# A change to a kernel

A Trainium2 kernel in raw Bass. Each change is traced through the code before it is run; then its result is given, and at the end why.

## The inputs

From the reference program:

~~~python
kernel_name = 'mk_gnn_preln_d2_gnn_r16_192b42'
~~~

The reference program's inputs, by name, type and shape:

~~~text
x: float32 [3125, 256]
src: int32 [100000]
dst: int32 [100000]
edge_attr_64: float32 [100000, 64]
edge_type_16: int32 [100000]
L0_gnn_W1: float32 [320, 256]
L0_gnn_b1: float32 [256]
L0_gnn_W2: float32 [256, 256]
L0_gnn_b2: float32 [256]
L0_gnn_Wg: float32 [320, 256]
L0_gnn_bg: float32 [256]
L0_gnn_gamma: float32 [256]
L0_gnn_beta: float32 [256]
L1_gnn_Wf: float32 [16, 256, 256]
L1_gnn_Wb: float32 [16, 256, 256]
L1_gnn_loop_weight: float32 [256, 256]
L1_gnn_forward_bias: float32 [256]
L1_gnn_backward_bias: float32 [256]
L1_gnn_self_bias: float32 [256]
~~~

## The kernel

This version passes the check below. Parts that the changes do not touch are left out, as marked.

~~~python
import concourse.bass as bass
from concourse import mybir
from contextlib import ExitStack
F32 = mybir.dt.float32
F32R = mybir.dt.float32r
I32 = mybir.dt.int32
ALU = mybir.AluOpType
ACT = mybir.ActivationFunctionType
AX = mybir.AxisListType
RMAX = bass.bass_isa.ReduceOp.max
P = 128
NODES, H, DE, RELS = 3125, 256, 64, 16
EDGES = 100000
NB = -(-NODES // P)
NPAD = NB * P
LAST = NODES - (NB - 1) * P
J = 4
SE = J * P
ST = -(-EDGES // SE)
COLS = ST * J
HK = H // P
AW = H + 2
NQ = RELS
EPS = 1e-5
NW = 15
OB = 6
SI = COLS // 8
S1 = 12
T1 = 2 * SI + NQ // 2 + 1
S2 = SI // 4 + 1
T2 = T1 + 2 * SI + 4
RG = 4
RI = P // RG
RR = COLS // RG
RP = ST // RG
GS = 4
QS = 24
assert ST == GS + QS * NQ // 2 and QS % GS == 0 and QS == NB - 1
assert ST % 2 == 0 and NQ % 2 == 0 and NB % 5 == 0 and (NB - 1) % OB == 0
assert ST % GS == 0 and COLS % RG == 0 and ST % RG == 0 and SI == S1 * (NQ // 2) + 2 == 2 * (S2 + QS)
def gnn_program(nc, x, dst_l, src_l, typ_l, ea_t, W1, b1, W2, b2, Wg, bg, gamma, beta,
                Wrel, Wl, fbias, bbias, sbias, out):
    ptab = nc.dram_tensor("ptab", (NPAD, 2 * H), F32, kind="Internal").ap()
    proj = [nc.dram_tensor(f"proj{d}", (RELS * NPAD, H), F32, kind="Internal").ap() for d in range(2)]
    sorted1 = nc.dram_tensor("sorted1", (P, COLS), F32, kind="Internal").ap()
    sorted2 = nc.dram_tensor("sorted2", (P, COLS), F32, kind="Internal").ap()
    ctx = ExitStack()
    with ctx:
        def sb(name, shape, dt=F32):
            return ctx.enter_context(nc.sbuf_tensor(name, shape, dt))
        def pb(name, shape):
            return ctx.enter_context(nc.psum_tensor(name, shape, F32))
        def sem(name):
            return ctx.enter_context(nc.semaphore(name))
# ... lines 55 to 78 left out
        dst_f = sb("dst_f", [P, COLS])
        src_f = sb("src_f", [P, COLS])
        row_src = sb("row_src", [P, COLS], I32)
# ... lines 82 to 84 left out
        row_dst = sb("row_dst", [P, COLS], I32)
# ... lines 86 to 88 left out
        gslot = sb("gslot", [P, GS, J], I32)
# ... lines 90 to 116 left out
        hT = hr[:, 0:12800].rearrange("p (c k n) -> p c k n", c=2, k=HK)
        wsp = hr[:, 12800:16896].rearrange("p (a c k f) -> p a c k f", a=2, c=2, k=HK)
        slot_iota, slot_base = srt[:, 0:P].bitcast(I32), srt[:, P:P + NB].bitcast(I32)
        onehot2 = [t.rearrange("p (a j n) -> p a j n", j=J, n=P) for t in (fa[:, 8192:8192 + GS * SE], fa[:, 4224:4224 + 3 * SE])]
        PARTS = ((1, 0), (0, 1), (0, 0))
# ... lines 122 to 125 left out
        pslots = [pu[:, 0, :], pu[:, 1, :], pg[:, 0:2, :].rearrange("p j f -> p (j f)"),
                  pg[:, 2:4, :].rearrange("p j f -> p (j f)"), pc[:, 0:2, :].rearrange("p j f -> p (j f)")]
# ... lines 128 to 151 left out
        s_wlo = sem("s_wlo")
# ... lines 153 to 165 left out
        s_in1 = sem("s_in1")
        s_out2 = sem("s_out2")
        s_plan = sem("s_plan")
        s_rows = sem("s_rows")
        s_gath = [[sem(f"s_gath{k}_{h}") for h in range(GS if k else 2)] for k in range(3)]
        s_back = sem("s_back")
        s_ea = [sem(f"s_ea{k}") for k in range(2)]
# ... lines 173 to 187 left out
        s_sagg = sem("s_sagg")
        s_sadd = sem("s_sadd")
        s_done = [None] + [sem(f"s_done{k}") for k in (1, 2)]
        s_rows2 = sem("s_rows2")
        s_xagg = [sem(f"s_xagg{k}") for k in range(3)]
        s_self = sem("s_self")
        s_selfadd = sem("s_selfadd")
# ... lines 195 to 197 left out
        s_pev = [sem(f"s_pev{k}") for k in range(5)]
        s_pst = [sem(f"s_pst{k}") for k in range(5)]
# ... lines 200 to 203 left out
        block = ctx.enter_context(nc.Block())
        def past(s, n):
            return not isinstance(s, int) or s >= n
        def evacuate(eng, copy, q, b):
            n = b % 5
            eng.wait_ge(s_proj, NB * q + b + 1)
            if b >= 5:
                eng.wait_ge(s_pst[n], 16 * (5 * q + b // 5))
            elif past(q, 1):
                eng.wait_ge(s_pst[n], 16 * 5 * q)
            copy(pstage[n].rearrange("p r f -> p (r f)"), pslots[n]).then_inc(s_pev[n], 1)
        def supertiles(eng):
            yield 0, 0, 0
            yield 1, 1, 0
            with eng.Fori(0, ST // 2 - 1) as i:
                yield 2 * i + 2, 0, i + 1
                yield 2 * i + 3, 1, i + 1
        def windows_of(eng, k, s, n):
            _, words = nc.values_load_multi_w_load_instructions(
                win[k][0:1, bass.ds(s, n)], engines=(eng.engine,), min_val=0, max_val=(1 << 24) - 1,
                skip_runtime_bounds_check_because="the program packs them")
            return [(bounded(eng, w & 31), bounded(eng, (w >> 5) & 31), (w >> 10) & 0x3FFF) for w in words]
        def bounded(eng, v):
            return eng.snap(nc.s_assert_within(v, 0, NB - 1, skip_runtime_bounds_check_because="they are blocks' numbers"))
        def quads(eng):
            for n in range(GS):
                yield n, n, 0
            with eng.Fori(1, ST // GS) as i:
                for n in range(GS):
                    yield GS * i + n, n, i
        @block.sync
        def _(sp):
            for t, a in ((dst_i, dst_l), (src_t, src_l), (typ_i, typ_l)):
                sp.dma_start(t[:, :], a).then_inc(s_idx, 16)
# ... lines 238 to 256 left out
            for s, par, pair in supertiles(sp):
                if past(s, 2):
                    sp.wait_ge(s_eal, s - 1)
                for h in range(2):
                    sp.dma_start(ea[h * DE:(h + 1) * DE, par, :],
                                 ea_t[bass.ds(s, 1), :, :].rearrange("o d e -> (o d) e")).then_inc(s_ea[par], 16)
            wv = Wrel.rearrange("(q r) (k p) f -> q p k r f", r=2, p=P)
            pv = [proj[d].rearrange("(q r b p) f -> q p b r f", r=2, b=NB, p=P) for d in range(2)]
            def load_weights(q, par):
                for kk in range(HK):
                    sp.dma_start(wraw[:, par, kk, :, :],
                                 wv[bass.ds(q, 1), :, kk, :, :].rearrange("q p r f -> (q p) r f")).then_inc(s_wrel[par], 16)
            def store_projections(q, d):
                for b in range(NB):
                    n = b % 5
                    sp.wait_ge(s_pev[n], 5 * q + b // 5 + 1)
                    sp.dma_start(pv[d][bass.ds(q - d * (NQ // 2), 1), :, b, :, :].rearrange("q p r f -> (q p) r f"),
                                 pstage[n]).then_inc(s_pst[n], 16)
            def relations(i, d, last=False):
                for u in range(2):
                    q = 2 * i + u
                    store_projections(q, d)
                    if not last:
                        sp.wait_ge(s_wlo, q + 1)
                        load_weights(q + 2, u)
            sp.wait_ge(s_core, ST)
# ... lines 283 to 291 left out
            for g in range(RG):
                sp.dma_start(key[g * RI:(g + 1) * RI, :].rearrange("i (k r) -> i k r", r=RR),
                             sorted1.rearrange("(k i) (g r) -> g i k r", i=RI, r=RR)[g]).then_inc(s_in1, 16)
            with sp.Fori(NQ // 4, NQ // 4 + 2) as i:
                relations(i, 1)
            sp.wait_ge(s_sort, T2)
            sp.dma_start(sorted2, srt[:, :]).then_inc(s_out2, 16)
            sp.wait_ge(s_out2, 16)
# ... lines 300 to 304 left out
                relations(i, 1)
            relations(NQ // 2 - 1, 1, last=True)
            for n in range(5):
                sp.wait_ge(s_pst[n], 16 * 5 * NQ)
            for b in range(0, NB - 1, OB):
                sp.wait_ge(s_final, b + OB)
                sp.dma_start(out[b * P:(b + OB) * P, :].rearrange("(b p) f -> p b f", p=P), res[:, b:b + OB, :]).then_inc(s_out, 16)
# ... lines 312 to 315 left out
        def _(pool):
            nc.gpsimd.iota(slot_iota, pattern=[[1, P]], base=0, channel_multiplier=0)
            nc.gpsimd.iota(slot_base, pattern=[[P, NB]], base=0, channel_multiplier=0)
            nc.gpsimd.memset(ident[:, :], 0.0)
            nc.gpsimd.memset(ones_row[:, :], 1.0).then_inc(s_pool, 1)
            pool.wait_ge(s_pool, 1)
            nc.gpsimd.affine_select(out=ident[:, :], in_=ident[:, :], compare_op=ALU.not_equal, fill=1.0,
                                    base=0, pattern=[[-1, P]], channel_multiplier=1).then_inc(s_memset, 1)
            def reduce_windows(k):
                pool.wait_ge(s_wmm[k], 1)
                nc.gpsimd.partition_all_reduce(wall[k].rearrange("p a s -> p (a s)"),
                                               wred.rearrange("p a s -> p (a s)"), P, RMAX).then_inc(s_wall[k], 1)
            for k in range(3):
                for c, more in ((s_xoh[k], 0), (s_xagg[k], 0), (s_xadd[k], 1)):
                    pool.sem_inc(c, NB + more)
            reduce_windows(0)
            for k in range(2):
                pool.wait_ge(s_tabst[k], 16 * ((NB + 1 - k) // 2))
            pool.wait_ge(s_ready, 1)
            for s, n, rnd in quads(pool):
                if past(s, 2):
                    pool.wait_ge(s_u, s - 1)
                    pool.wait_ge(s_gsum, s - 1)
                pool.wait_ge(s_plan, GS // 2 * rnd + n // 2 + 1)
                pool.sem_inc(s_go, 1)
                for j in range(J):
                    pool.indirect_dma_start(pbuf[:, n % 2, j, :], None, ptab[:, :],
                                            bass.IndirectOffsetOnAxis(ap=slot[:, n, j:j + 1], axis=0)
                                            ).then_inc(s_gath[0][n % 2], 16)
            pool.wait_ge(s_zero[0], 1)
            for k in (1, 2):
                if k == 2:
                    reduce_windows(1)
                for n in range(5):
                    pool.wait_ge(s_pst[n], 16 * 5 * (NQ // 2) * k)
                for s, n, rnd in quads(pool):
                    if past(s, GS):
                        pool.wait_ge(s_done[k], s - GS + 1)
                    elif k == 2:
                        pool.wait_ge(s_done[1], ST)
                    pool.wait_ge(s_rows if k == 1 else s_rows2, GS // 2 * rnd + n // 2 + 1)
                    pool.sem_inc(s_go, 1)
                    for j in range(J):
                        pool.indirect_dma_start(gbuf[:, n, j, 0:H], None, proj[k - 1][:, :],
                                                bass.IndirectOffsetOnAxis(ap=gslot[:, n, j:j + 1], axis=0)
                                                ).then_inc(s_gath[k][n], 16)
        @block.scalar
        def _(act):
            def sqrt_var(k):
                act.wait_ge(s_var[k], 1)
                nc.scalar.activation(rstd[:, :], mv[:, :, 1], ACT.Sqrt, bias=eps_t[:, 0:1]).then_inc(s_std[k], 1)
            def normalise(k, b, src, func):
                if b == 0:
                    act.wait_ge(s_norm[k], 1)
                nc.scalar.activation(acc[:, b, 0:H], src[:, b, 0:H], func, bias=nmr[:, b:b + 1],
                                     scale=rstd[:, b:b + 1]).then_inc(s_h[k], 1)
# ... lines 372 to 379 left out
            def features_high(s, par, pair):
                act.wait_ge(s_ea[par], 32 * (pair + 1))
                if past(s, 2):
                    act.wait_ge(s_u, s - 1)
                    act.wait_ge(s_g, s - 1)
                nc.scalar.copy(eas[:, par, :], ea[:, par, :]).then_inc(s_eah, 1)
            def relu_high(s, par):
                act.wait_ge(s_u, s + 1)
                if past(s, 2):
                    act.wait_ge(s_core, s - 1)
                for k in range(HK):
                    last = nc.scalar.activation(uT[:, par, 0, k, :], pu[:, k, :], ACT.Relu)
                last.then_inc(s_relu, 1)
            def gates(s, par):
                act.wait_ge(s_gsum, s + 1)
                nc.scalar.activation(gate[:, par, :, :], gate[:, par, :, :], ACT.Sigmoid).then_inc(s_gate, 1)
            def messages_high(s, par):
                act.wait_ge(s_msg, s + 1)
                if past(s, 2):
                    act.wait_ge(s_add[0], s - 1)
                nc.scalar.copy(msg[:, par, 0, :, :], gate[:, par, :, :]).then_inc(s_mhi, 1)
            def take_plan(s, n):
                nc.scalar.copy(slot[:, n:n + 2, :].rearrange("p a c -> p (a c)"),
                               src_t[:, bass.ds(J * s, 2 * J)]).then_inc(s_plan, 1)
# ... lines 404 to 427 left out
            def transposed_high(b):
                act.wait_ge(s_tr[1], b + 1)
                nc.scalar.copy(hT[:, 0, :, b * P:(b + 1) * P],
                               pa[:, b % 2, 0:H].rearrange("p (k n) -> p k n", k=HK)).then_inc(s_hhi, 1)
            for b in range(NB):
                normalise(2, b, res, ACT.Relu)
                if b >= 1:
                    transposed_high(b - 1)
            transposed_high(NB - 1)
            def relations(i, next_i, every=False):
                for u in range(2):
                    if next_i is True or u == 0:
                        weights_high(2 * i + u + 1, 1 - u, i + u)
                    for b in range(NB):
                        if every or b % 5 % 2 == 0:
                            evacuate(act, nc.scalar.copy, 2 * i + u, b)
            def weights_high(q, par, half):
                act.wait_ge(s_wrel[par], 16 * HK * (half + 1))
                if past(q, 2):
                    act.wait_ge(s_proj, NB * (q - 1))
                nc.scalar.copy(wsp[:, par, 0, :, :].rearrange("p k f -> p (k f)"),
                               wraw[:, par, :, :, :].rearrange("p k r f -> p (k r f)")).then_inc(s_whi, 1)
            weights_high(0, 0, 0)
            relations(0, True, every=True)
            with act.Fori(1, NQ // 4) as i:
                relations(i, True, every=True)
            with act.Fori(NQ // 4, NQ // 2 - 1) as i:
                relations(i, True)
            relations(NQ // 2 - 1, False)
            def take_rows2(s, n, rnd):
                for h in (n, n + 1):
                    if past(rnd, 1):
                        act.wait_ge(s_gath[2][h], 16 * J * rnd)
                    else:
                        act.wait_ge(s_gath[1][h], 16 * J * (ST // GS))
                nc.scalar.copy(gslot[:, n:n + 2, :].rearrange("p a j -> p (a j)"),
                               row_dst[:, bass.ds(J * s, 2 * J)]).then_inc(s_rows2, 1)
            act.wait_ge(s_wmm[1], 1)
            for n in range(0, GS, 2):
                take_rows2(n, n, 0)
            for b in range(NB):
                act.wait_ge(s_mean, b + 1)
                nc.scalar.copy(acc[:, b, :], iota[:, 0:1].to_broadcast([P, AW])).then_inc(s_zero[1], 1)
            with act.Fori(1, ST // GS) as i:
                for n in range(0, GS, 2):
                    take_rows2(GS * i + n, n, i)
        @block.tensor
        def _(pe):
            def transposes(k, b):
                pe.wait_ge(s_h[2 * k], b + 1)
                if b >= 2:
                    pe.wait_ge(s_hT[k], b - 1)
                for kk in range(HK):
                    last = nc.tensor.transpose(pa[:, b % 2, kk * P:(kk + 1) * P], acc[:, b, kk * P:(kk + 1) * P], ident[:, :])
                last.then_inc(s_tr[k], 1)
            def table(b):
                pe.wait_ge(s_hT[0], b + 1)
                if b >= 2:
                    pe.wait_ge(s_tabc, b - 1)
                for kk in range(HK):
                    nc.tensor.matmul(pu[:, b % 2, :], hTt[:, b % 2, kk, :], wtop[:, kk, :], start=(kk == 0), stop=False)
                nc.tensor.matmul(pu[:, b % 2, :], ones_row[:, :], brow[:, :], start=False, stop=True).then_inc(s_tab, 1)
            def own(b):
                pe.wait_ge(s_hT[1], b + 1)
                if b >= 2:
                    pe.wait_ge(s_selfadd, b - 1)
                for n, (a, c) in enumerate(PARTS):
                    for kk in range(HK):
                        last = nc.tensor.matmul(pu[:, b % 2, 0:H], hT[:, a, kk, b * P:(b + 1) * P], w2s[:, c, kk, :],
                                                start=(n == kk == 0), stop=(n == 2 and kk == HK - 1))
                last.then_inc(s_self, 1)
# ... lines 499 to 562 left out
            def sum_messages(s, par, w):
                sum_edges(0, s, par, [msg[:, par, c, :, :] for c in (1, 0)], (s_mlo, s + 1), H, w)
            def sum_messages_further(par, w):
                sum_further(0, par, [msg[:, par, c, :, :] for c in (1, 0)], H, w)
            def sum_projections(k, s, n, rnd, w):
                sum_edges(k, s, n % 2, [gbuf[:, n, :, :]], (s_gath[k][n], 16 * J * (rnd + 1)), AW, w)
                sum_further(k, n % 2, [gbuf[:, n, :, :]], AW, w)
            def sum_backward(s, n, rnd, w):
                lo, hi, wx = w
                def products2(out, at):
                    for j in range(J):
                        last = nc.tensor.matmul(out[:, 0:AW], onehot2[at // GS][:, at % GS, j, :], gbuf[:, n, j, :],
                                                start=(j == 0), stop=(j == J - 1))
                    return last
# ... lines 577 to 614 left out
                    transposes(1, b + 1)
                own(b)
            pe.wait_ge(s_selfadd, NB)
            def project(q, u, b, d):
                n = b % 5
                if b >= 5 or past(q, 1):
                    pe.wait_ge(s_pev[n], 5 * q + b // 5)
                if d:
                    nc.tensor.matmul(pslots[n].rearrange("p (r f) -> p r f", r=2), ones_k[:, :],
                                     bias_k[:, 1:2, :].to_broadcast([P, 2, H]), start=True, stop=False)
                for m, (a, c) in enumerate(PARTS):
                    for kk in range(HK):
                        last = nc.tensor.matmul(pslots[n], hT[:, a, kk, b * P:(b + 1) * P], wsp[:, u, c, kk, :],
                                                start=(not d and m == 0 and kk == 0), stop=(m == 2 and kk == HK - 1))
                last.then_inc(s_proj, 1)
            def forward_relations(i):
                for u in range(2):
                    pe.wait_ge(s_wlo, 2 * i + u + 1)
                    for b in range(NB):
                        project(2 * i + u, u, b, 0)
            forward_relations(0)
            with pe.Fori(1, NQ // 4) as i:
                forward_relations(i)
            for n, w in enumerate(windows_of(pe, 0, 0, GS)):
                sum_projections(1, n, n, 0, w)
            with pe.Fori(0, NQ // 4) as i:
                for u in range(2):
                    q = 2 * i + NQ // 2 + u
                    pe.wait_ge(s_wlo, q + 1)
                    project(q, u, 0, 1)
                    for m in range(QS):
                        project(q, u, m + 1, 1)
                        t = QS * u + m
                        if m % GS == 0:
                            w = windows_of(pe, 0, 2 * QS * i + GS + t, GS)
                        sum_projections(1, 2 * QS * i + GS + t, m % GS, 2 * QS // GS * i + 1 + t // GS, w[m % GS])
            pe.wait_ge(s_add[1], ST)
            pe.wait_ge(s_win[1], 1)
            for s, n, rnd in quads(pe):
# ... lines 654 to 657 left out
        def _(dve):
            n_link = [0]
            def link(ins):
                n_link[0] += 1
                ins.then_inc(s_dve, 1)
                dve.wait_ge(s_dve, n_link[0])
# ... lines 664 to 685 left out
            def add_own(b):
                dve.wait_ge(s_self, b + 1)
                last = nc.vector.scalar_tensor_tensor(out=res[:, b, :], in0=pu[:, b % 2, 0:H], scalar=2.0,
                                                      in1=res[:, b, :], op0=ALU.mult, op1=ALU.add)
                last.then_inc(s_selfadd, 1)
            def window_extremes(k, blk):
                v = blk.rearrange("p (s j) -> p s j", j=J)
                nc.vector.tensor_reduce(wred[:, 0, :], v, AX.X, ALU.max)
                link(nc.vector.tensor_reduce(wred[:, 1, :], v, AX.X, ALU.min))
                nc.vector.tensor_scalar(wred[:, 1, :], wred[:, 1, :], -1.0, None, ALU.mult).then_inc(s_wmm[k], 1)
# ... lines 696 to 731 left out
            def split(parts, raw):
                link(nc.vector.tensor_copy(parts[0], raw))
                nc.vector.tensor_tensor(parts[1], raw, parts[0], ALU.subtract)
            def split_row(parts, raw):
                link(nc.vector.tensor_copy(parts, raw))
                link(nc.vector.tensor_tensor(raw, raw, parts, ALU.subtract))
                link(nc.vector.tensor_scalar(parts, parts, ident[0:2, 0:1], None, ALU.mult))
                link(nc.vector.scalar_tensor_tensor(out=parts, in0=raw, scalar=ident[0:2, 1:2], in1=parts,
                                                    op0=ALU.mult, op1=ALU.add))
# ... lines 741 to 753 left out
            def add_gathered(s, par, pair):
                dve.wait_ge(s_g, s + 1)
                dve.wait_ge(s_gath[0][par], 16 * J * (pair + 1))
                if past(s, 2):
                    dve.wait_ge(s_mlo, s - 1)
                nc.vector.tensor_tensor(gate[:, par, :, :], pg[:, :, :], pbuf[:, par, :, H:2 * H], ALU.add).then_inc(s_gsum, 1)
            def features_low(s, par):
                dve.wait_ge(s_eah, s + 1)
                low = slice(DE, 2 * DE)
                nc.vector.tensor_tensor(eas[low, par, :], ea[low, par, :], eas[low, par, :], ALU.subtract).then_inc(s_eal, 1)
            def relu_low(s, par):
                dve.wait_ge(s_relu, s + 1)
                nc.vector.scalar_tensor_tensor(out=uT[:, par, 1, :, :], in0=pu[:, :, :], scalar=0.0, in1=uT[:, par, 0, :, :],
                                               op0=ALU.max, op1=ALU.subtract).then_inc(s_ulo, 1)
            def one_hot(k, s, par, keys, w):
                lo, hi, wx = w
                if past(s, 2):
                    dve.wait_ge(s_agg[k], s - 1)
                compare(k, par, lo, s, keys).then_inc(s_oh[k], 1)
            def compare(k, at, b, s, keys):
                nodes = (iota_p if k else iota[:, :]).unsqueeze(1).to_broadcast([P, J, P])
                own_keys = keys[:, bass.ds(J * s, J)].unsqueeze(2).to_broadcast([P, J, P])
                return nc.vector.scalar_tensor_tensor(out=(onehot0, onehot, onehot2[at // GS])[k][:, at % GS, :, :], in0=nodes, scalar=base[:, bass.ds(b, 1)],
                                                      in1=own_keys, op0=ALU.add, op1=ALU.is_equal)
            def messages(s, par):
                dve.wait_ge(s_core, s + 1)
                dve.wait_ge(s_gate, s + 1)
                nc.vector.tensor_tensor(gate[:, par, :, :], gate[:, par, :, :], pc[:, :, :], ALU.mult).then_inc(s_msg, 1)
            def messages_low(s, par):
                dve.wait_ge(s_mhi, s + 1)
                if past(s, 2):
                    dve.wait_ge(s_add[0], s - 1)
                nc.vector.tensor_tensor(msg[:, par, 1, :, :], gate[:, par, :, :], msg[:, par, 0, :, :],
                                        ALU.subtract).then_inc(s_mlo, 1)
            def add_sums(k, s, par, keys, width, w):
                lo, hi, wx = w
                def add_block(b):
                    dve.wait_ge(s_add[k], s + 1)
                    dve.wait_ge(s_xadd[k], wx + b)
                    dve.wait_ge(s_xagg[k], wx + b)
                    t = acc[:, bass.ds(b, 1), 0:width].rearrange("p o f -> p (o f)")
                    nc.vector.tensor_tensor(t, t, pa[:, 1 - par, 0:width], ALU.add).then_inc(s_xadd[k], 1)
                with dve.If(hi > lo):
                    compare(k, 2, bounded(dve, lo + 1), s, keys).then_inc(s_xoh[k], 1)
                dve.wait_ge(s_xadd[k], wx + lo + 1)
                if past(s, 1):
                    dve.wait_ge(s_add[k], s)
                dve.wait_ge(s_agg[k], s + 1)
                t = acc[:, bass.ds(lo, 1), 0:width].rearrange("p o f -> p (o f)")
                nc.vector.tensor_tensor(t, t, pa[:, par, 0:width], ALU.add).then_inc(s_add[k], 1)
                with dve.If(hi > lo):
                    with dve.If(hi > lo + 1):
                        with dve.Fori(lo + 2, hi + 1) as b:
                            add_block(b - 1)
                            compare(k, 2, b, s, keys).then_inc(s_xoh[k], 1)
                    add_block(hi)
                dve.sem_inc(s_done[k], 1)
            def compare2(s, n, w):
                lo, hi, wx = w
                if past(s, GS):
                    dve.wait_ge(s_agg[2], s - GS + 1)
                compare(2, n, lo, s, src_f).then_inc(s_oh[2], 1)
                if past(s, 2):
                    dve.wait_ge(s_sagg, s - 1)
                compare(2, GS + n % 2, bounded(dve, lo + 1), s, src_f).then_inc(s_soh, 1)
            def add2(s, n, w):
                lo, hi, wx = w
                def add(b, sums):
                    t = acc[:, bass.ds(b, 1), :].rearrange("p o f -> p (o f)")
                    return nc.vector.tensor_tensor(t, t, sums[:, 0:AW], ALU.add)
                dve.wait_ge(s_xadd[2], wx + lo + 2)
                if past(s, 1):
                    dve.wait_ge(s_sadd, s)
                dve.wait_ge(s_agg[2], s + 1)
                add(lo, first_sums[n]).then_inc(s_add[2], 1)
                dve.wait_ge(s_add[2], s + 1)
                dve.wait_ge(s_sagg, s + 1)
                add(bounded(dve, lo + 1), second_sums[n % 2]).then_inc(s_sadd, 1)
                with dve.If(hi > lo + 1):
                    with dve.Fori(lo + 2, hi + 1) as b:
                        dve.wait_ge(s_xadd[2], wx + b)
                        compare(2, GS + 2, b, s, src_f).then_inc(s_xoh[2], 1)
                        dve.wait_ge(s_sadd, s + 1)
                        dve.wait_ge(s_xagg[2], wx + b)
                        add(b, further_sums).then_inc(s_xadd[2], 1)
                dve.sem_inc(s_done[2], 1)
# ... lines 840 to 851 left out
                def add_block(b):
                    dve.wait_ge(s_add[0], s + 1)
                    dve.wait_ge(s_xadd[0], wx + b)
                    dve.wait_ge(s_xagg[0], wx + b)
                    t = acc[:, bass.ds(b, 1), 0:H].rearrange("p o f -> p (o f)")
                    nc.vector.tensor_tensor(t, t, pa[:, 1 - par, 0:H], ALU.add).then_inc(s_xadd[0], 1)
# ... lines 858 to 924 left out
            def weights_low(q, par):
                dve.wait_ge(s_whi, q + 1)
                nc.vector.tensor_tensor(wsp[:, par, 1, :, :].rearrange("p k f -> p (k f)"),
                                        wraw[:, par, :, :, :].rearrange("p k r f -> p (k r f)"),
                                        wsp[:, par, 0, :, :].rearrange("p k f -> p (k f)"), ALU.subtract).then_inc(s_wlo, 1)
            def sort_step(before, c):
                if not isinstance(before, int) or before > 0:
                    dve.wait_ge(s_sort, before)
                    dve.sem_inc(s_step, 1)
                top = tops[:, 8 * c:8 * c + 8]
                nc.vector.max(out=top, in_=key[:, :]).then_inc(s_sort, 1)
                dve.wait_ge(s_sort, before + 1)
                dve.sem_inc(s_step, 1)
                nc.vector.match_replace(out=key[:, :], in_to_replace=top, in_values=key[:, :], imm_value=0.0).then_inc(s_sort, 1)
            def keep_sorted(before, it, n):
                if not isinstance(it, int):
                    it = dve.snap(nc.s_assert_within(it, 0, SI - n, skip_runtime_bounds_check_because="the callers see to it"))
                dve.wait_ge(s_sort, before)
                nc.vector.tensor_copy(srt[:, bass.ds(8 * it, 8 * n)], tops[:, 0:8 * n]).then_inc(s_sort, 1)
            def forward_relations(i):
                for u in range(2):
                    weights_low(2 * i + u + 1, 1 - u)
                    before = (2 * S1 + 1) * (2 * i + u)
                    for n in range(S1):
                        sort_step(before + 2 * n, n)
                    keep_sorted(before + 2 * S1, S1 * (2 * i + u), S1)
            def sort_rest():
                rest = SI - S1 * (NQ // 2)
                before = T1 - 2 * rest - 1
                for n in range(rest):
                    sort_step(before + 2 * n, n)
                keep_sorted(before + 2 * rest, SI - rest, rest)
            def sort_region(i, u, half):
                before = T1 + (SI + 2) * i + (2 * S2 + 1) * u
                steps = S2 - u
                if u == half == 0:
                    dve.wait_ge(s_in1, 16 * RG)
                for c in range(2 * half, steps if half == QS // 2 - 1 else 2 * half + 2):
                    sort_step(before + 2 * c, c)
                if half == QS // 2 - 1:
                    keep_sorted(before + 2 * steps, SI // 2 * i + S2 * u, steps)
            weights_low(0, 0)
            forward_relations(0)
            with dve.Fori(1, NQ // 4) as i:
                forward_relations(i)
            sort_rest()
            def take_rows(k, s, n):
                table = row_src[:, :] if k == 1 else row_dst[:, :]
                if not isinstance(s, int):
                    s = dve.snap(nc.s_assert_within(s, 0, ST - 2, skip_runtime_bounds_check_because="an If sees to the last"))
                nc.vector.tensor_copy(gslot[:, n:n + 2, :].rearrange("p a j -> p (a j)"),
                                      table[:, bass.ds(J * s, 2 * J)]).then_inc(s_rows, 1)
            def order_by_source():
                dve.wait_ge(s_back, 16 * RG * (P // RI))
                key_i, blk_i = key[:, :].bitcast(I32), src_blk.bitcast(I32)
                link(nc.vector.tensor_scalar(row_dst[:, :], key_i, 16, 4095, ALU.logical_shift_right, ALU.bitwise_and))
                link(nc.vector.tensor_copy(src_f[:, :], row_dst[:, :]))
                link(nc.vector.tensor_scalar(blk_i, key_i, 23, 31, ALU.logical_shift_right, ALU.bitwise_and))
                link(nc.vector.tensor_copy(src_blk, blk_i))
                link(nc.vector.tensor_scalar(row_dst[:, :], key_i, 65535, None, ALU.bitwise_and))
                window_extremes(1, src_blk)
# ... lines 986 to 993 left out
                for b in range(NB):
                    nc.vector.scalar_tensor_tensor(out=res[:, b, :], in0=acc[:, b, 0:H], scalar=inv[:, b:b + 1],
                                                   in1=res[:, b, :], op0=ALU.mult, op1=ALU.add).then_inc(done, 1)
            take_rows(1, 0, 0)
            take_rows(1, 2, 2)
            w = windows_of(dve, 0, 0, GS)
            one_hot(1, 0, 0, dst_f, w[0])
            for n in range(1, GS):
                one_hot(1, n, n % 2, dst_f, w[n])
                add_sums(1, n - 1, 1 - n % 2, dst_f, AW, w[n - 1])
                if n == 2:
                    take_rows(1, GS, 0)
            with dve.Fori(0, NQ // 4) as i:
                with dve.If(i > NQ // 4 - 2):
                    order_by_source()
                for u in range(2):
                    q = 2 * i + NQ // 2 + u
                    for m in range(QS):
                        s = 2 * QS * i + GS + QS * u + m
                        if m % GS == 0:
                            w = windows_of(dve, 0, s - 1, GS + 1)
                        if m % 2 == 1:
                            with dve.If(i < 2):
                                sort_region(i, u, m // 2)
                        one_hot(1, s, m % 2, dst_f, w[m % GS + 1])
                        add_sums(1, s - 1, 1 - m % 2, dst_f, AW, w[m % GS])
                        if m % 2 == 0 and not (u == 1 and m == QS - 2):
                            take_rows(1, s + 2, (m + 2) % GS)
                        elif m % 2 == 0:
                            with dve.If(i < NQ // 4 - 1):
                                take_rows(1, s + 2, (m + 2) % GS)
                        if (m + 1) % 5 % 2 == 1:
                            evacuate(dve, nc.vector.tensor_copy, q, m + 1)
                        if m == 1 and u == 0:
                            weights_low(q + 1, 1)
                        elif m == 1:
                            with dve.If(i < NQ // 4 - 1):
                                weights_low(q + 1, 0)
            w = windows_of(dve, 0, ST - 1, 1)[0]
            add_sums(1, ST - 1, 1, dst_f, AW, w)
            dve.wait_ge(s_xadd[1], w[2] + w[1] + 1)
# ... lines 1035 to 1039 left out
            dve.wait_ge(s_zero[1], NB)
            def backward_quad(i, last=False):
                w = windows_of(dve, 1, GS * i, GS + (0 if last else 2))
                for n in range(GS):
                    if n + 2 < len(w):
                        compare2(GS * i + n + 2, (n + 2) % GS, w[n + 2])
                    add2(GS * i + n, n, w[n])
                return w
            for n in range(5):
                dve.wait_ge(s_pst[n], 16 * 5 * NQ)
            for n, w in enumerate(windows_of(dve, 1, 0, 2)):
                compare2(n, n, w)
            backward_quad(0)
            with dve.Fori(1, ST // GS - 1) as i:
                backward_quad(i)
            w = backward_quad(ST // GS - 1, last=True)[-1]
            dve.wait_ge(s_xadd[2], w[2] + w[1] + 1)
            dve.wait_ge(s_sadd, ST)
            mean(2, s_final)
_INS = ['x', 'dst_l', 'src_l', 'typ_l', 'ea_t', 'W1', 'b1', 'W2', 'b2', 'Wg', 'bg', 'gamma', 'beta',
        'Wrel', 'Wl', 'fbias', 'bbias', 'sbias']
def kernel(**inputs):
# ... lines 1062 to 1064 left out
    def order(a, fill):
        a = np.asarray(a)
        full = np.full((ST * SE,) + a.shape[1:], fill, a.dtype)
        full[:EDGES] = a
        return full.reshape((ST, P, J) + a.shape[1:])
# ... lines 1070 to 1083 left out
    for name in _INS:
        a = np.ascontiguousarray(named[name])
        arrays["in_" + name] = a
        args.append(nc.dram_tensor("in_" + name, a.shape, mybir.dt.from_np(a.dtype), kind="ExternalInput").ap())
    args.append(nc.dram_tensor("out_0", (NODES, H), F32, kind="ExternalOutput").ap())
# ... lines 1089 to 1092 left out
~~~

## The check

Each version is built for the chip and then run in the instruction-level simulator with its race detector on. The run must end, and the outputs must be finite and agree with the reference within bounds. A version can fail by a data race, a semaphore race, a deadlock, NaN or inf, wrong values, a read of memory that it has not written, or a refusal by the build. The simulator fills memory that was never written with NaN and refuses most reads of bytes that still belong to an earlier tile.

## Change 1, to the kernel above

~~~diff
--- before.py
+++ after.py
@@ -28,13 +28,14 @@
 S1 = 12
 T1 = 2 * SI + NQ // 2 + 1
 S2 = SI // 4 + 1
-T2 = T1 + 2 * SI + 4
 RG = 4
 RI = P // RG
 RR = COLS // RG
 RP = ST // RG
 GS = 4
 QS = 24
+QQ = QS // GS
+T2 = T1 + (2 * GS + 1) * QQ * (NQ // 4) + 5
 assert ST == GS + QS * NQ // 2 and QS % GS == 0 and QS == NB - 1
 assert ST % 2 == 0 and NQ % 2 == 0 and NB % 5 == 0 and (NB - 1) % OB == 0
 assert ST % GS == 0 and COLS % RG == 0 and ST % RG == 0 and SI == S1 * (NQ // 2) + 2 == 2 * (S2 + QS)
@@ -166,7 +167,7 @@
         s_in1 = sem("s_in1")
         s_out2 = sem("s_out2")
         s_plan = sem("s_plan")
-        s_rows = sem("s_rows")
+        s_rows = [None] + [sem(f"s_rows{k}") for k in (1, 2)]
         s_gath = [[sem(f"s_gath{k}_{h}") for h in range(GS if k else 2)] for k in range(3)]
         s_back = sem("s_back")
         s_ea = [sem(f"s_ea{k}") for k in range(2)]
@@ -188,7 +189,6 @@
         s_sagg = sem("s_sagg")
         s_sadd = sem("s_sadd")
         s_done = [None] + [sem(f"s_done{k}") for k in (1, 2)]
-        s_rows2 = sem("s_rows2")
         s_xagg = [sem(f"s_xagg{k}") for k in range(3)]
         s_self = sem("s_self")
         s_selfadd = sem("s_selfadd")
@@ -204,13 +204,18 @@
         block = ctx.enter_context(nc.Block())
         def past(s, n):
             return not isinstance(s, int) or s >= n
-        def evacuate(eng, copy, q, b):
-            n = b % 5
+        def loop(eng, first, end):
+            eng.addr_align(256)
+            return eng.Fori(first, end)
+        def place(q, b):
+            return (GS, q) if b == 0 else ((b - 1) % GS, QQ * q + (b - 1) // GS)
+        def quad_place(q, r, n):
+            return n, QQ * q + r
+        def evacuate(eng, copy, q, b, at):
+            n, use = at
             eng.wait_ge(s_proj, NB * q + b + 1)
-            if b >= 5:
-                eng.wait_ge(s_pst[n], 16 * (5 * q + b // 5))
-            elif past(q, 1):
-                eng.wait_ge(s_pst[n], 16 * 5 * q)
+            if past(use, 1):
+                eng.wait_ge(s_pst[n], 16 * use)
             copy(pstage[n].rearrange("p r f -> p (r f)"), pslots[n]).then_inc(s_pev[n], 1)
         def supertiles(eng):
             yield 0, 0, 0
@@ -223,6 +228,9 @@
                 win[k][0:1, bass.ds(s, n)], engines=(eng.engine,), min_val=0, max_val=(1 << 24) - 1,
                 skip_runtime_bounds_check_because="the program packs them")
             return [(bounded(eng, w & 31), bounded(eng, (w >> 5) & 31), (w >> 10) & 0x3FFF) for w in words]
+        def bounded_to(eng, v, most):
+            return v if isinstance(v, int) else eng.snap(nc.s_assert_within(
+                v, 0, most, skip_runtime_bounds_check_because="an If sees to the last"))
         def bounded(eng, v):
             return eng.snap(nc.s_assert_within(v, 0, NB - 1, skip_runtime_bounds_check_because="they are blocks' numbers"))
         def quads(eng):
@@ -231,6 +239,9 @@
             with eng.Fori(1, ST // GS) as i:
                 for n in range(GS):
                     yield GS * i + n, n, i
+        def forward_quads(eng, i, u):
+            with loop(eng, 0, QQ) as r:
+                yield r, GS + 2 * QS * i + QS * u + GS * r, 2 * QQ * i + QQ * u + r + 1
         @block.sync
         def _(sp):
             for t, a in ((dst_i, dst_l), (src_t, src_l), (typ_i, typ_l)):
@@ -268,8 +279,8 @@
                                  wv[bass.ds(q, 1), :, kk, :, :].rearrange("q p r f -> (q p) r f")).then_inc(s_wrel[par], 16)
             def store_projections(q, d):
                 for b in range(NB):
-                    n = b % 5
-                    sp.wait_ge(s_pev[n], 5 * q + b // 5 + 1)
+                    n, use = place(q, b)
+                    sp.wait_ge(s_pev[n], use + 1)
                     sp.dma_start(pv[d][bass.ds(q - d * (NQ // 2), 1), :, b, :, :].rearrange("q p r f -> (q p) r f"),
                                  pstage[n]).then_inc(s_pst[n], 16)
             def relations(i, d, last=False):
@@ -305,7 +316,7 @@
                 relations(i, 1)
             relations(NQ // 2 - 1, 1, last=True)
             for n in range(5):
-                sp.wait_ge(s_pst[n], 16 * 5 * NQ)
+                sp.wait_ge(s_pst[n], 16 * NQ * (1 if n == GS else QQ))
             for b in range(0, NB - 1, OB):
                 sp.wait_ge(s_final, b + OB)
                 sp.dma_start(out[b * P:(b + OB) * P, :].rearrange("(b p) f -> p b f", p=P), res[:, b:b + OB, :]).then_inc(s_out, 16)
@@ -347,13 +358,13 @@
                 if k == 2:
                     reduce_windows(1)
                 for n in range(5):
-                    pool.wait_ge(s_pst[n], 16 * 5 * (NQ // 2) * k)
+                    pool.wait_ge(s_pst[n], 16 * (NQ // 2) * k * (1 if n == GS else QQ))
                 for s, n, rnd in quads(pool):
                     if past(s, GS):
                         pool.wait_ge(s_done[k], s - GS + 1)
                     elif k == 2:
                         pool.wait_ge(s_done[1], ST)
-                    pool.wait_ge(s_rows if k == 1 else s_rows2, GS // 2 * rnd + n // 2 + 1)
+                    pool.wait_ge(s_rows[k], GS // 2 * rnd + n // 2 + 1)
                     pool.sem_inc(s_go, 1)
                     for j in range(J):
                         pool.indirect_dma_start(gbuf[:, n, j, 0:H], None, proj[k - 1][:, :],
@@ -434,13 +445,33 @@
                 if b >= 1:
                     transposed_high(b - 1)
             transposed_high(NB - 1)
-            def relations(i, next_i, every=False):
+            def take_rows(k, s, n, rnd):
+                for h in (n, n + 1):
+                    if past(rnd, 1):
+                        act.wait_ge(s_gath[k][h], 16 * J * rnd)
+                    elif k == 2:
+                        act.wait_ge(s_gath[1][h], 16 * J * (ST // GS))
+                nc.scalar.copy(gslot[:, n:n + 2, :].rearrange("p a j -> p (a j)"),
+                               (row_src if k == 1 else row_dst)[:, bass.ds(J * s, 2 * J)]).then_inc(s_rows[k], 1)
+            def forward_relations(i):
                 for u in range(2):
-                    if next_i is True or u == 0:
-                        weights_high(2 * i + u + 1, 1 - u, i + u)
+                    weights_high(2 * i + u + 1, 1 - u, i + u)
                     for b in range(NB):
-                        if every or b % 5 % 2 == 0:
-                            evacuate(act, nc.scalar.copy, 2 * i + u, b)
+                        evacuate(act, nc.scalar.copy, 2 * i + u, b, place(2 * i + u, b))
+            def backward_relations(i, last=False):
+                for u in range(2):
+                    q = 2 * i + NQ // 2 + u
+                    if not (last and u):
+                        weights_high(q + 1, 1 - u, i + NQ // 4 + u)
+                    evacuate(act, nc.scalar.copy, q, 0, place(q, 0))
+                    for r, s, t in forward_quads(act, i, u):
+                        for n in range(GS):
+                            evacuate(act, nc.scalar.copy, q, GS * r + 1 + n, quad_place(q, r, n))
+                            if n % 2 == 1 and not (last and u):
+                                take_rows(1, s + GS + n - 1, n - 1, t + 1)
+                            elif n % 2 == 1:
+                                with act.If(r < QQ - 1):
+                                    take_rows(1, bounded_to(act, s + GS + n - 1, ST - 2), n - 1, t + 1)
             def weights_high(q, par, half):
                 act.wait_ge(s_wrel[par], 16 * HK * (half + 1))
                 if past(q, 2):
@@ -448,29 +479,24 @@
                 nc.scalar.copy(wsp[:, par, 0, :, :].rearrange("p k f -> p (k f)"),
                                wraw[:, par, :, :, :].rearrange("p k r f -> p (k r f)")).then_inc(s_whi, 1)
             weights_high(0, 0, 0)
-            relations(0, True, every=True)
-            with act.Fori(1, NQ // 4) as i:
-                relations(i, True, every=True)
-            with act.Fori(NQ // 4, NQ // 2 - 1) as i:
-                relations(i, True)
-            relations(NQ // 2 - 1, False)
-            def take_rows2(s, n, rnd):
-                for h in (n, n + 1):
-                    if past(rnd, 1):
-                        act.wait_ge(s_gath[2][h], 16 * J * rnd)
-                    else:
-                        act.wait_ge(s_gath[1][h], 16 * J * (ST // GS))
-                nc.scalar.copy(gslot[:, n:n + 2, :].rearrange("p a j -> p (a j)"),
-                               row_dst[:, bass.ds(J * s, 2 * J)]).then_inc(s_rows2, 1)
+            forward_relations(0)
+            with loop(act, 1, NQ // 4) as i:
+                forward_relations(i)
+            for t in range(2):
+                for n in range(0, GS, 2):
+                    take_rows(1, GS * t + n, n, t)
+            with act.Fori(0, NQ // 4 - 1) as i:
+                backward_relations(i)
+            backward_relations(NQ // 4 - 1, last=True)
             act.wait_ge(s_wmm[1], 1)
             for n in range(0, GS, 2):
-                take_rows2(n, n, 0)
+                take_rows(2, n, n, 0)
             for b in range(NB):
                 act.wait_ge(s_mean, b + 1)
                 nc.scalar.copy(acc[:, b, :], iota[:, 0:1].to_broadcast([P, AW])).then_inc(s_zero[1], 1)
-            with act.Fori(1, ST // GS) as i:
+            with loop(act, 1, ST // GS) as i:
                 for n in range(0, GS, 2):
-                    take_rows2(GS * i + n, n, i)
+                    take_rows(2, GS * i + n, n, i)
         @block.tensor
         def _(pe):
             def transposes(k, b):
@@ -615,23 +641,24 @@
                     transposes(1, b + 1)
                 own(b)
             pe.wait_ge(s_selfadd, NB)
-            def project(q, u, b, d):
-                n = b % 5
-                if b >= 5 or past(q, 1):
-                    pe.wait_ge(s_pev[n], 5 * q + b // 5)
+            def project(q, u, b, at, d):
+                n, use = at
+                cols = slice(b * P, (b + 1) * P) if isinstance(b, int) else bass.ds(b * P, P)
+                if past(use, 1):
+                    pe.wait_ge(s_pev[n], use)
                 if d:
                     nc.tensor.matmul(pslots[n].rearrange("p (r f) -> p r f", r=2), ones_k[:, :],
                                      bias_k[:, 1:2, :].to_broadcast([P, 2, H]), start=True, stop=False)
                 for m, (a, c) in enumerate(PARTS):
                     for kk in range(HK):
-                        last = nc.tensor.matmul(pslots[n], hT[:, a, kk, b * P:(b + 1) * P], wsp[:, u, c, kk, :],
+                        last = nc.tensor.matmul(pslots[n], hT[:, a, kk, cols], wsp[:, u, c, kk, :],
                                                 start=(not d and m == 0 and kk == 0), stop=(m == 2 and kk == HK - 1))
                 last.then_inc(s_proj, 1)
             def forward_relations(i):
                 for u in range(2):
                     pe.wait_ge(s_wlo, 2 * i + u + 1)
                     for b in range(NB):
-                        project(2 * i + u, u, b, 0)
+                        project(2 * i + u, u, b, place(2 * i + u, b), 0)
             forward_relations(0)
             with pe.Fori(1, NQ // 4) as i:
                 forward_relations(i)
@@ -641,13 +668,12 @@
                 for u in range(2):
                     q = 2 * i + NQ // 2 + u
                     pe.wait_ge(s_wlo, q + 1)
-                    project(q, u, 0, 1)
-                    for m in range(QS):
-                        project(q, u, m + 1, 1)
-                        t = QS * u + m
-                        if m % GS == 0:
-                            w = windows_of(pe, 0, 2 * QS * i + GS + t, GS)
-                        sum_projections(1, 2 * QS * i + GS + t, m % GS, 2 * QS // GS * i + 1 + t // GS, w[m % GS])
+                    project(q, u, 0, place(q, 0), 1)
+                    for r, s, t in forward_quads(pe, i, u):
+                        w = windows_of(pe, 0, s, GS)
+                        for n in range(GS):
+                            project(q, u, GS * r + 1 + n, quad_place(q, r, n), 1)
+                            sum_projections(1, s + n, n, t, w[n])
             pe.wait_ge(s_add[1], ST)
             pe.wait_ge(s_win[1], 1)
             for s, n, rnd in quads(pe):
@@ -954,26 +980,16 @@
                 for n in range(rest):
                     sort_step(before + 2 * n, n)
                 keep_sorted(before + 2 * rest, SI - rest, rest)
-            def sort_region(i, u, half):
-                before = T1 + (SI + 2) * i + (2 * S2 + 1) * u
-                steps = S2 - u
-                if u == half == 0:
-                    dve.wait_ge(s_in1, 16 * RG)
-                for c in range(2 * half, steps if half == QS // 2 - 1 else 2 * half + 2):
-                    sort_step(before + 2 * c, c)
-                if half == QS // 2 - 1:
-                    keep_sorted(before + 2 * steps, SI // 2 * i + S2 * u, steps)
+            def sort_second(quads_before, c, last=False):
+                before = T1 + (2 * GS + 1) * quads_before + 2 * c
+                sort_step(before, c)
+                if last:
+                    keep_sorted(before + 2, GS * quads_before, c + 1)
             weights_low(0, 0)
             forward_relations(0)
-            with dve.Fori(1, NQ // 4) as i:
+            with loop(dve, 1, NQ // 4) as i:
                 forward_relations(i)
             sort_rest()
-            def take_rows(k, s, n):
-                table = row_src[:, :] if k == 1 else row_dst[:, :]
-                if not isinstance(s, int):
-                    s = dve.snap(nc.s_assert_within(s, 0, ST - 2, skip_runtime_bounds_check_because="an If sees to the last"))
-                nc.vector.tensor_copy(gslot[:, n:n + 2, :].rearrange("p a j -> p (a j)"),
-                                      table[:, bass.ds(J * s, 2 * J)]).then_inc(s_rows, 1)
             def order_by_source():
                 dve.wait_ge(s_back, 16 * RG * (P // RI))
                 key_i, blk_i = key[:, :].bitcast(I32), src_blk.bitcast(I32)
@@ -994,41 +1010,32 @@
                 for b in range(NB):
                     nc.vector.scalar_tensor_tensor(out=res[:, b, :], in0=acc[:, b, 0:H], scalar=inv[:, b:b + 1],
                                                    in1=res[:, b, :], op0=ALU.mult, op1=ALU.add).then_inc(done, 1)
-            take_rows(1, 0, 0)
-            take_rows(1, 2, 2)
             w = windows_of(dve, 0, 0, GS)
             one_hot(1, 0, 0, dst_f, w[0])
             for n in range(1, GS):
                 one_hot(1, n, n % 2, dst_f, w[n])
                 add_sums(1, n - 1, 1 - n % 2, dst_f, AW, w[n - 1])
-                if n == 2:
-                    take_rows(1, GS, 0)
-            with dve.Fori(0, NQ // 4) as i:
-                with dve.If(i > NQ // 4 - 2):
+            def forward_sums(i, u, sorting=False, last=False):
+                if not last:
+                    weights_low(2 * i + NQ // 2 + u + 1, 1 - u)
+                for r, s, t in forward_quads(dve, i, u):
+                    w = windows_of(dve, 0, s - 1, GS + 1)
+                    for n in range(GS):
+                        one_hot(1, s + n, n % 2, dst_f, w[n + 1])
+                        add_sums(1, s + n - 1, 1 - n % 2, dst_f, AW, w[n])
+                        if sorting:
+                            sort_second(2 * QQ * i + QQ * u + r, n, last=(n == GS - 1))
+            dve.wait_ge(s_in1, 16 * RG)
+            with dve.Fori(0, NQ // 8) as i:
+                for u in range(2):
+                    forward_sums(i, u, sorting=True)
+            for c in range(2):
+                sort_second(QQ * (NQ // 4), c, last=(c == 1))
+            for i in range(NQ // 8, NQ // 4):
+                if i == NQ // 4 - 1:
                     order_by_source()
                 for u in range(2):
-                    q = 2 * i + NQ // 2 + u
-                    for m in range(QS):
-                        s = 2 * QS * i + GS + QS * u + m
-                        if m % GS == 0:
-                            w = windows_of(dve, 0, s - 1, GS + 1)
-                        if m % 2 == 1:
-                            with dve.If(i < 2):
-                                sort_region(i, u, m // 2)
-                        one_hot(1, s, m % 2, dst_f, w[m % GS + 1])
-                        add_sums(1, s - 1, 1 - m % 2, dst_f, AW, w[m % GS])
-                        if m % 2 == 0 and not (u == 1 and m == QS - 2):
-                            take_rows(1, s + 2, (m + 2) % GS)
-                        elif m % 2 == 0:
-                            with dve.If(i < NQ // 4 - 1):
-                                take_rows(1, s + 2, (m + 2) % GS)
-                        if (m + 1) % 5 % 2 == 1:
-                            evacuate(dve, nc.vector.tensor_copy, q, m + 1)
-                        if m == 1 and u == 0:
-                            weights_low(q + 1, 1)
-                        elif m == 1:
-                            with dve.If(i < NQ // 4 - 1):
-                                weights_low(q + 1, 0)
+                    forward_sums(i, u, last=(u == 1 and i == NQ // 4 - 1))
             w = windows_of(dve, 0, ST - 1, 1)[0]
             add_sums(1, ST - 1, 1, dst_f, AW, w)
             dve.wait_ge(s_xadd[1], w[2] + w[1] + 1)
@@ -1050,7 +1057,7 @@
             for n, w in enumerate(windows_of(dve, 1, 0, 2)):
                 compare2(n, n, w)
             backward_quad(0)
-            with dve.Fori(1, ST // GS - 1) as i:
+            with loop(dve, 1, ST // GS - 1) as i:
                 backward_quad(i)
             w = backward_quad(ST // GS - 1, last=True)[-1]
             dve.wait_ge(s_xadd[2], w[2] + w[1] + 1)
~~~

### Trace

1. Hunks in order.
 - Constants: `QQ` added, `T2` recomputed from the quads.
 - Semaphores: `s_rows` becomes a list for k = 1, 2, and `s_rows2` goes.
 - Helpers: `loop`, `place`, `quad_place`, `bounded_to`, `forward_quads`. `evacuate` takes `at` and waits `s_pst[n] >= 16*use`.
 - SP: `store_projections` uses `place`; the final `s_pst` wait is scaled by slot.
 - Pool: `s_pst` waits scaled by slot; `s_rows[k]`.
 - ACT: all evacuations, plus `take_rows` for both k (gslot, row_src, row_dst).
 - PE: `project` takes `at` and slices hT dynamically; a quad loop is added.
 - DVE: `sort_second` replaces `sort_region`; `take_rows` and the DVE evacuations go; `forward_sums` is new; `order_by_source` runs at python i == 3; `wait_ge(s_in1)` is hoisted.
 - DVE tail: `loop` around `backward_quad`.

2. Constants. NB = 25, ST = 196, COLS = 784, SI = 98, NQ = 16, GS = 4, QS = 24, QQ = 6. T1 = 196 + 8 + 1 = 205 and T2 = 205 + 9*6*4 + 5 = 426.

3. Sort counts. The loop over i = 0, 1 and u = 0, 1 with r = 0..5 gives 24 quads. Each has four `sort_step` (8 increments) and one `keep_sorted` (1). First quad: before = 205, 207, 209, 211, keep at 213, next quad 214 = 205 + 9. Last quad (23): before = 412, keep waits 420, ends at 421. The tail has c = 0 at 421, c = 1 at 423, keep at 425, ends at 426 = T2. Steps are 96 + 2 = 98 = SI. The largest copy starts at column 8*96 = 768 and is 16 wide, ending at 784. Rewriting `tops` after the keep is held by `dve.wait_ge(s_sort, before)`. Sort counts close.

4. Does SP's `sp.wait_ge(s_sort, T2)` form a cycle? SP reaches it after the stores of q = 10, 11 and the loads of weights 12, 13. DVE reaches 426 after relation 11, having used weights up to 12. Nothing SP does after the wait is needed earlier. `order_by_source` waits for `s_back` at i = 3. The lines that issue that transfer are left out, but its place in DVE's sequence matches the old one. No cycle.

5. Slot numbering. `place(q, 0)` is (4, q). Blocks 1..24 go to slots 0..3 with use 6q + (b-1)//4. For q = 0: b = 1 → (0, 0), b = 5 → (0, 1), b = 24 → (3, 5). For q = 1: b = 1 → (0, 6). For q = 15: b = 24 → (3, 95), b = 0 → (4, 15). `quad_place(q, r, n)` with b = 4r + 1 + n gives (n, 6q + r), the same. PE waits `s_pev[n] >= use`, SP waits `use + 1`, ACT waits `s_pst[n] >= 16*use`, so each pstage and each PSUM slot is reused only after its earlier use. The hT slice reaches b = 24, ending at 3200, in bounds.

6. Totals that follow: SP increments `s_pst[4]` once per q, 16 per DMA, so its final value is 16*16 = 256. Slots 0..3 end at 16*96 = 1536. Before the change every slot ended at 16*5*16 = 1280. Every full-count wait must therefore have moved.

7. ACT `take_rows(1, ...)`. Before the loop t = 0, 1 copy rounds 0 and 1. Round 1 waits `s_gath[1][h] >= 64`, which needs pool's round 0. That needs the forward stores: 16*8*6 = 768 on slots 0..3 and 128 on slot 4, which the scaled pool wait asks for exactly. In the loop at i = 0, u = 0, r = 0: s = 4, t = 1, and n = 1 copies supertiles 8, 9 as round 2 after `s_gath >= 128`. Gathers 4 and 5 need `s_done[1] >= 1` and 2, and DVE reaches those before `forward_sums`. At n = 3, gathers 6 and 7 need 3 and 4, where 4 comes from `add_sums(3)` in the first quad. The count is 4 + 2*48 - 2 = 98 = 2*49. The last quad is skipped by `act.If(r < QQ - 1)`. Closed.

8. Could hoisting `weights_low` to the front of `forward_sums` block? It needs `weights_high(q+1)`, which waits `s_proj >= NB*q`: all of relation q-1. PE's last project of q-1 needs one-hots and extra sums up to the quad's third supertile, which DVE has already issued, pool's gathers up to that supertile, and ACT's evacuations. ACT issues `weights_high` ahead of block 0 of q. For q = 8, ACT asks `s_wrel[1] >= 32*5`, weights 1, 3, 5, 7, 9. No cycle.

9. ACT's read of row_src. Its writer is in left-out DVE code. ACT gets there after `s_proj` counts that PE posts behind `s_wlo` and `s_selfadd`, both DVE increments. Whether the writer lies before those cannot be read; nothing is rested on it.

10. Remaining full-count waits on `s_pst`. SP's final one is scaled: 256 for slot 4, 1536 otherwise. Pool's at k = 2 is scaled: 16*8*2 = 256 for slot 4. DVE, before its first `compare2`, has `for n in range(5):` with `dve.wait_ge(s_pst[n], 16 * 5 * NQ)`. Does a hunk touch it? The hunk around `order_by_source` and `add_sums(1, ST - 1, ...)` ends at `dve.wait_ge(s_xadd[1], w[2] + w[1] + 1)`. The next begins at `for n, w in enumerate(windows_of(dve, 1, 0, 2)):`, the line right after this wait. It stays at 1280 for all five slots.

11. Following it: slots 0..3 reach 1536, so n = 0..3 pass. For n = 4, `s_pst[4]` reaches 256 and stops. The only printed increment is `pstage[n]).then_inc(s_pst[n], 16)`, once per q on that slot. The exact scaled waits (and previously 16*5*q as use count) leave no room for another producer. DVE never issues `compare2(0, 0, w)`, so `s_oh[2]`, `s_done[2]` and `s_final` stay short. SP then waits forever at `sp.wait_ge(s_final, b + OB)`, and pool at `s_done[2] >= 1` in its second round.

12. The rest. The added operands are legal: ACT reads PSUM slots and writes SBUF pstage, and the gslot copy is int32 to int32 as `take_rows2` had it. `s_rows[1]` has only ACT as producer, as has `s_rows[2]`. What `addr_align(256)` does in the builder is not shown.

13. Weighing. Sort, slot, row and weight counts all agree up to the end of the forward direction. The unscaled DVE wait on slot 4 is certain on every schedule: 1280 asked, 256 available. No race was found ahead of it. The forecast is that the kernel hangs just before the backward sums.

Verdict before the run: it deadlocks (chance of passing: 3 in 100).

### Result

The version was refused by the build.

~~~text
AssertionError: a register-held lhsT / LDWEIGHTS address is not supported with float32r operands
  line 1096, in kernel: gnn_program(nc, *args)
  line 500, in gnn_program: @block.tensor
  line 675, in _: project(q, u, GS * r + 1 + n, quad_place(q, r, n), 1)
  line 654, in project: last = nc.tensor.matmul(pslots[n], hT[:, a, kk, cols], wsp[:, u, c, kk, :],
~~~

## Trying a fix

The build refuses a `float32r` matmul whose stationary operand has a register-held address. In `project` that operand is `hT[:, a, kk, cols]`. The backward call passes `GS * r + 1 + n`, where `r` is the register of the new loop in `forward_quads`, so `cols` becomes `bass.ds(b * P, P)`. The old loop over `m` was unrolled in Python and gave fixed columns. PE therefore needs blocks 1 to 24 as integers; `i` and `q` may stay registers, since they reach only counts and window numbers. Unrolling `r` on PE alone supplies this and leaves ACT and DVE with their rolled quads; rolled PE quads would need an extra copy of hT. Steps 10 and 11 found a second fault: DVE still asks 1280 of `s_pst[4]`, which ends at 256.

~~~diff
--- before.py
+++ after.py
@@ -670,5 +670,6 @@
                     pe.wait_ge(s_wlo, q + 1)
                     project(q, u, 0, place(q, 0), 1)
-                    for r, s, t in forward_quads(pe, i, u):
+                    for r in range(QQ):
+                        s, t = GS + 2 * QS * i + QS * u + GS * r, 2 * QQ * i + QQ * u + r + 1
                         w = windows_of(pe, 0, s, GS)
                         for n in range(GS):
@@ -1054,5 +1055,5 @@
                 return w
             for n in range(5):
-                dve.wait_ge(s_pst[n], 16 * 5 * NQ)
+                dve.wait_ge(s_pst[n], 16 * NQ * (1 if n == GS else QQ))
             for n, w in enumerate(windows_of(dve, 1, 0, 2)):
                 compare2(n, n, w)
~~~

Every `hT` slice is now fixed, while `s`, `t` and the slot uses keep the values that `forward_quads` gave, so PE runs the same order of projections and sums. The DVE wait now asks 1536 of slots 0 to 3 and 256 of slot 4, exactly what SP posts. The remaining risks are DVE's extra loop level, whose build the refusal hid, and ACT's read of `row_src`, whose writer is left out. The printed counts close, so a pass is likely. Chance of passing: 77 in 100.

The patched version passed the check.

The pass confirms that, with the patch, the build accepts PE's matmuls and the run ends; it was not run on a chip. The patch cures both faults. It gives up the rolled quad loop on PE alone, and the `bass.ds(b * P, P)` branch of `cols` is now dead and could go. Neither hunk was run alone, so the need for the DVE one rests on the count of the printed increments. ACT's read of `row_src`, whose writer is in left-out lines, drew no race report in this run.

## Why change 1 failed

The deciding rule is the build's own, given in its message: a float32r stationary operand needs an address fixed at build time. Before the change, Python integers for every block kept it so. The second rule is that a wait for at least a count above all the increments never passes. Five uses of every slot in each relation had made one full count right for all slots; `place` ended that.

On a chip. The build refuses this version, so no program exists and nothing reaches a chip.

The trace in hindsight. Step 5 took up the new slice and closed it as "ending at 3200, in bounds". Only its range was tested, not that a loop register had entered the address of a stationary operand. Step 12 then declared "The added operands are legal" while naming only ACT's evacuation and the gslot copy; PE's matmul was not among them. The printed warning was the register branch of `cols`, standing in the lhsT position, together with `F32R` and the high and low products of `PARTS`.

The slot counts of steps 5 and 6 hold on recount, and steps 10 and 11 found a real second fault in them. The refused build never let it run. Step 13 ranked this hang first, though a refusal by the build comes before any wait.

To carry over. When an unrolled loop is rolled into a register loop, list each matmul operand whose slice now depends on the counter, and check whether a float32r lhsT has gained a register-held address. In this build such an address was refused.
